# A change to a kernel

A Trainium2 kernel in raw Bass. Each change is traced through the code before it is run; then its result is given, and at the end why.

## The inputs

The reference program's inputs, by name, type and shape:

~~~text
x: float32 [32, 64, 256]
ctx_2048: float32 [32, 64, 256]
L0_attn_w_q: float32 [256, 2048]
L0_attn_b_q: float32 [2048]
L0_attn_w_k: float32 [256, 2048]
L0_attn_b_k: float32 [2048]
L0_attn_w_v: float32 [256, 2048]
L0_attn_b_v: float32 [2048]
L0_attn_w_o: float32 [2048, 256]
L0_attn_b_o: float32 [256]
L0_xattn_w: float32 [256]
L0_xattn_u: float32 [256]
L0_ffn_gate_w: float32 [16, 256]
L0_ffn_expert_up_w: float32 [16, 352, 256]
L0_ffn_expert_down_w: float32 [16, 256, 176]
L0_ffn_shared_up_w: float32 [704, 256]
L0_ffn_shared_down_w: float32 [256, 352]
L1_attn_Wq: float32 [256, 256]
L1_attn_Wk: float32 [256, 256]
L1_attn_Wv: float32 [256, 256]
L1_attn_Wout: float32 [256, 256]
L1_attn_lambda_q1: float32 [8]
L1_attn_lambda_k1: float32 [8]
L1_attn_lambda_q2: float32 [8]
L1_attn_lambda_k2: float32 [8]
L1_attn_rms_weight: float32 [16]
L1_xattn_decay: float32 []
L1_xattn_W_in: float32 [256, 256]
L1_xattn_b_in: float32 [256]
L1_xattn_W_out: float32 [256, 256]
L1_xattn_b_out: float32 [256]
L1_xattn_gamma: float32 [256]
L1_xattn_beta: float32 [256]
L1_ffn_weight: float32 [256, 256]
L1_ffn_rram_variation: float32 [256, 256]
~~~

## The kernel

This version passes the check below. Parts that the changes do not touch are left out, as marked.

~~~python
import numpy as np
import concourse.bass as bass
from concourse import mybir
from contextlib import ExitStack
BATCH, SEQ, DIM = 32, 64, 256
P = 128
KC = DIM // P
TOK = 256
NBLK = BATCH * SEQ // TOK
TC = TOK // P
BB = TOK // SEQ
NEG = -1e38
H0, D0 = 16, 128
GH = 4
# ... lines 15 to 49 left out
def attention_and_wkv(nc, x, ctx_ch, w_qkv, w_o, b_qkv, b_o, wkv_wu, ident_h, mask_h, x_mid):
# ... lines 51 to 55 left out
    with ExitStack() as st:
# ... lines 57 to 85 left out
        qk = sb("qk", [P, 2, GH, 2, TOK])
# ... lines 87 to 268 left out
        def _(pe):
# ... lines 270 to 300 left out
            def scores(n, par):
# ... lines 302 to 306 left out
                for c in range(TC):
                    for hh in range(GH):
                        for s in range(2):
                            t0 = c * P + s * SEQ
                            mm = nc.tensor.matmul(
                                p_score[SEQ * s:SEQ * s + SEQ, c * GH + hh, :],
                                qk[:, par, hh, 0, t0:t0 + SEQ], qk[:, par, hh, 1, t0:t0 + SEQ],
# ... lines 314 to 422 left out
        def _(act):
# ... lines 424 to 433 left out
            def copy_qk(n, g, hh, par):
# ... lines 435 to 438 left out
                for o in range(2):
                    ins = nc.scalar.activation(qk[:, par, hh, o, :],
# ... lines 441 to 732 left out
def experts_and_layer1(nc, x_mid, summary, w_up, w_down, gate, sel_h, w_qk, w_v, w_wo, lambdas,
# ... lines 734 to 739 left out
    with ExitStack() as st:
# ... lines 741 to 760 left out
        circ = sb("circ", [P, P])
# ... lines 762 to 768 left out
        xin = sb("xin", [P, TC, DIM])
        xres = sb("xres", [P, TC, DIM])
        xnm = sb("xnm", [P, TC, DIM])
        xtn = sb("xtn", [P, KC, TOK])
        xt_hi = sb("xt_hi", [P, KC, TOK], f32r)
        xt_lo = sb("xt_lo", [P, KC, TOK], f32r)
        silu = sb("silu", [P, 2, TOK])
        act_w = sb("act_w", [P, 2, 2, TOK])
        lg_t = sb("lg_t", [NEXP, TOK])
        lg = sb("lg", [P, TC, NEXP])
        r2 = sb("r2", [P, 5, TC])
        gpad = sb("gpad", [P, TC, 16])
        grep = sb("grep", [P, TC, 16])
        gtop = sb("gtop", [P, TC, 8])
        gsel = sb("gsel", [P, TC, 8])
        gmask = sb("gmask", [P, TC, 4])
        epad = sb("epad", [P, TC, 24])
        erep = sb("erep", [P, TC, 24])
        etop = sb("etop", [P, TC, 8])
        esel = sb("esel", [P, TC, 8])
        cw = sb("cw", [P, TC, NEXP])
        cw16 = sb("cw16", [P, TC, 3, 32], bf16)
        cw_t = sb("cw_t", [96, TOK], bf16)
        nstat = sb("nstat", [P, 5, TC, 6])
        nmv = sb("nmv", [P, 5, TC, 2])
        nrs = sb("nrs", [P, 5, TC])
        x3 = sb("x3", [P, TC, DIM])
        att = sb("att", [P, TC, DIM])
        xt1 = sb("xt1", [P, KC, TOK])
        bc = sb("bc", [P, TC, DIM])
        rope = sb("rope", [P, 2, TOK])
        q_bd = sb("q_bd", [P, 4, TC, P])
        UW = USUB * SEQ
        work = sb("work", [P, 5 * UW])
        k_bd = work[:, 0:2 * UW].rearrange("p (n a b) -> p n a b", n=2, b=SEQ)
        ex = work[:, 2 * UW:4 * UW].rearrange("p (n a b) -> p n a b", n=2, b=SEQ)
        k_st = work[:, 4 * UW:].rearrange("p (m c b) -> p m c b", m=4, b=SEQ)
        TW = 2 * KC * P
        stage = [work[:, n * 2 * TW:(n + 1) * 2 * TW] for n in range(2)]
        rmx = sb("rmx", [P, 2, USUB])
        rsm = sb("rsm", [P, USUB])
        rin = sb("rin", [P, 2, USUB])
        dif = sb("dif", [P, 2, USUB // 2 * SEQ])
        wt = sb("wt", [P, 2, 2, P])
        v_bd = sb("v_bd", [P, TC, 2, H1 // 2, 32])
        ss = sb("ss", [P, 2 * H1])
        ssr = sb("ssr", [P, 2 * H1])
        keep = sb("keep", [P, 2 * H1])
        xq = sb("xq", [P, TC, DIM], bf16)
        xq_t = sb("xq_t", [P, KC, TOK], bf16)
        xq_a = ex[:, 0, :, :].rearrange("p a b -> p (a b)")
        xq_b = ex[:, 1, :, :].rearrange("p a b -> p (a b)")
        sq = rope[:, :, :].rearrange("p a b -> p (a b)")
        att_t = rope
        x4 = wt[:, :, :, :].rearrange("p a b c -> p a (b c)")
        zn = dif
        p_g = pb("p_g", [P, 2, TOK])
        p_u = pb("p_u", [P, 2, TOK])
        p_c = pb("p_c", [P, 2, TOK])
        p_acc = pb("p_acc", [P, TC, DIM])
        p_s = [pb(f"p_s{n}", [P, 2 * TOK]) for n in range(2)]
        p_m = pb("p_m", [P, 2 * TOK])
        p_o = pb("p_o", [P, TC, DIM])
        names = """d_early f_done f_read f_chain g_read d_const d_w0 d_w1 d_x d_res d_bc d_out s_set set_chain const16 w_hi_done w_lo_done
            pre_done pre_read g_done u_done c_done tanh_done t_done a_done down_done x3_ready
            m_chain l_chain lnv0 lnv1 lnv2 lnv3 lnv4 lnr0 lnr1 lnr2 lnr3 lnr4 xn_ready xt_hi_done
            xt_split exg_done cw_ready n1_ready l_done l_read s_done s_read qk_ready
            kbd_ready inv1_ready scaled dif_ready pv_done o_read abs_done ss_ready
            ssr_ready att_ready xq_ready exp1_done""".split()
        S = {n: sem(n) for n in names}
        LAST = NBLK - 1
        NCONST = 13
        X_T, LG, LG_T, CW_T = range(4)
        NPRE = 4
        T1, VAL, CD, AT_T = 0, 1, 2, 2 + NUNIT
        NL = 3 + NUNIT
        XQ_T, FFN = range(2)
        NF = 2
        WOUT = 4 + NUNIT
        NS = 5 + NUNIT
# ... lines 849 to 858 stand in the diff
            7: [("pre_gate",), ("sum", 6), ("sum", 7), ("pv", 2), ("pv", 3), ("circ", 4), ("circ", 5)],
# ... lines 860 to 867 stand in the diff
            for a in SCHED[p]:
                if a[0] in ("qk", "score", "wout"):
                    SPOS[a] = len(SPOS)
        assert SPOS[("wout",)] == WOUT
        def sequence(i, parts, moe, stage_of, pre_of, end):
            for p in range(NPAIR):
                if "experts" in parts:
                    moe(i, p)
                for what, *args in SCHED[p]:
                    if what.startswith("pre_"):
                        if "prepare" in parts and what in pre_of:
                            pre_of[what](i + 1, *args)
                    elif what.startswith("f_"):
                        if "finish" in parts and what in stage_of:
                            stage_of[what](i - 2, *args)
                    elif "attend" in parts and what in stage_of:
                        stage_of[what](i - 1, *args)
            if "experts" in parts:
                end(i)
        FIRST, SECOND = {"experts", "prepare"}, {"experts", "prepare", "attend"}
        FULL = {"experts", "prepare", "attend", "finish"}
        FINAL = {"experts", "attend", "finish"}
        DRAIN = [{"attend", "finish"}, {"finish"}]
        PRE = [a for p in range(NPAIR) for a in SCHED[p] if a[0].startswith("pre_")]
        UT = [(u // 4, u // 2 % 2, u % 2) for u in range(NUNIT)]
        block = st.enter_context(nc.Block())
        @block.sync
        def _(sp):
            def weights(p):
                w = slice(2 * p, min(2 * p + 2, FT))
                n = (w.stop - w.start) * TW
                wait(sp, S["w_lo_done"], p - 1)
                sp.dma_start(stage[p % 2][:, 0:n], w_up[:, 2 * p * TW:2 * p * TW + n]
                             ).then_inc(S[f"d_w{p % 2}"], 16)
                sp.dma_start(down[:, w, :], w_down[:, w, :]).then_inc(S[f"d_w{p % 2}"], 16)
            sp.dma_start(xin[:, :, :], mid_blk[0]).then_inc(S["d_x"], 16)
            sp.dma_start(ident[:, :], ident_h).then_inc(S["d_early"], 16)
            sp.dma_start(gate_w[:, :, :], gate).then_inc(S["d_early"], 16)
            weights(0)
            sp.dma_start(sel[:, :, :], sel_h).then_inc(S["d_early"], 16)
            weights(1)
            sp.wait_ge(S["xn_ready"], 1)
            sp.dma_start(xin[:, :, :], mid_blk[1]).then_inc(S["d_x"], 16)
            sp.dma_start(xres[:, :, :], mid_blk[0]).then_inc(S["d_res"], 16)
            for p in range(2, NPAIR):
                weights(p)
            for dst, src in ((rope_t, rope_h), (bd_mask, bd_mask_h), (circ, circ_h), (mask16, mask_h),
                             (qk_w, w_qk), (v_w, w_v), (wo_w, w_wo), (rms_c, rms_col)):
                sp.dma_start(dst.ap(), src).then_inc(S["d_const"], 16)
            sp.dma_start(gamma_r[:, :], gamma.partition_broadcast(P)).then_inc(S["d_const"], 16)
            sp.dma_start(beta_r[:, :], beta.partition_broadcast(P)).then_inc(S["d_const"], 16)
            sp.dma_start(lam[:, :, :].rearrange("p a b -> p (a b)"),
                         lambdas.partition_broadcast(P)).then_inc(S["d_const"], 16)
            sp.dma_start(att[:, :, :], w_ffn[:, 0]).then_inc(S["d_const"], 16)
            sp.dma_start(xt1[:, :, :], w_ffn[:, 1]).then_inc(S["d_const"], 16)
            def residual(i):
                sp.wait_ge(S["x3_ready"], i)
                sp.dma_start(xres[:, :, :], mid_blk[i]).then_inc(S["d_res"], 16)
            def store(b):
                sp.wait_ge(S["f_read"], NF * (b + 1))
                sp.dma_start(out_blk[b], bc[:, :, :]).then_inc(S["d_out"], 16)
            def load(i):
                sp.wait_ge(S["xn_ready"], i)
                sp.dma_start(xin[:, :, :], mid_blk[i]).then_inc(S["d_x"], 16)
            def summary_load(b):
                wait(sp, S["d_out"], 16 * b)
                for s in range(2):
                    sp.dma_start(bc[SEQ * s:SEQ * s + SEQ, :, :],
                                 sum_blk[b][s].partition_broadcast(SEQ)).then_inc(S["d_bc"], 16)
            residual(1)
            load(2)
            summary_load(0)
            with sp.Fori(2, LAST) as i:
                residual(i)
                store(i - 2)
                load(i + 1)
                summary_load(i - 1)
            residual(LAST)
            for i in range(LAST, NBLK + 2):
                store(i - 2)
                if i <= NBLK:
                    summary_load(i - 1)
            sp.wait_ge(S["d_out"], 16 * NBLK)
        @block.gpsimd
        def _(pool):
            pool.memset(half[:, :], -0.5).then_inc(S["s_set"], 1)
            pool.memset(q_bd[:, :, :, :], 0.0).then_inc(S["s_set"], 1)
            pool.memset(v_bd[:, :, :, :, :], 0.0).then_inc(S["s_set"], 1)
            pool.memset(cw16[:, :, :, :], 0.0).then_inc(S["s_set"], 1)
            pool.memset(gpad[:, :, :], -1.0).then_inc(S["s_set"], 1)
            pool.memset(gsel[:, :, :], -1.0).then_inc(S["s_set"], 1)
            pool.memset(epad[:, :, :], -1.0).then_inc(S["s_set"], 1)
            pool.memset(esel[:, :, :], -1.0).then_inc(S["s_set"], 1)
            pool.wait_ge(S["s_set"], 8)
            pool.memset(cw16[:, :, 0, NEXP:NEXP + 1], 1.0).then_inc(S["s_set"], 1)
            def power(n, b):
                pool.wait_ge(S[f"lnv{n}"], b + 1)
                pool.tensor_tensor(nrs[:, n, :], nmv[:, n, :, 1], half[:, 0:TC], ALU.pow
                                   ).then_inc(S[f"lnr{n}"], 1)
            def spread_keys(b, u):
                m, hf, c = UT[u]
                if u % 4 == 0:
                    pool.wait_ge(S["qk_ready"], 4 * b + (2 if m == 0 else 4))
                    if u == 0:
                        wait(pool, S["d_const"], 16 * NCONST)
                if u >= 2:
                    pool.wait_ge(S["s_done"], NS * b + SPOS[("score", u - 2)] + 1)
                else:
                    wait(pool, S["s_done"], NS * b)
                pool.tensor_tensor(
                    k_bd[:, u % 2, :, :],
                    k_st[:, 2 * m + hf, c, :].unsqueeze(1).broadcast_to([P, USUB, SEQ]),
                    bd_mask[:, :].unsqueeze(2).broadcast_to([P, USUB, SEQ]), ALU.mult
                ).then_inc(S["kbd_ready"], 1)
            def scale(b, u):
                pool.wait_ge(S["inv1_ready"], NUNIT * b + u + 1)
                if u >= 2:
                    pool.wait_ge(S["l_done"], NL * b + CD + u - 1)
                else:
                    wait(pool, S["l_done"], NL * b)
                    wait(pool, S["xq_ready"], b)
                pool.tensor_tensor(ex[:, u % 2, :, :], ex[:, u % 2, :, :],
                                   rin[:, u % 2, :].unsqueeze(2).broadcast_to([P, USUB, SEQ]),
                                   ALU.mult).then_inc(S["scaled"], 1)
                pool.wait_ge(S["scaled"], NUNIT * b + u + 1)
                pool.tensor_tensor(dif[:, u % 2, :].rearrange("p (a b) -> p a b", b=SEQ),
                                   ex[:, u % 2, 0:USUB:2, :], ex[:, u % 2, 1:USUB:2, :], ALU.add
                                   ).then_inc(S["dif_ready"], 1)
            def rms(b):
                pool.wait_ge(S["ss_ready"], b + 1)
                pool.tensor_tensor(ssr[:, :], ss[:, :], half[:, :], ALU.pow).then_inc(S["ssr_ready"], 1)
            def sum_stage(b, u):
                scale(b, u)
            def moe(i, p):
                pass
            stages = {"norm1": lambda b: power(1, b), "keys": spread_keys, "sum": sum_stage,
                      "rms": rms, "f_norm_z": lambda b: power(2, b), "f_norm_y": lambda b: power(3, b),
                      "f_norm_x": lambda b: power(4, b)}
            pres = {"pre_norm": lambda b: power(0, b)}
            def end(i):
                pass
            power(0, 0)
            sequence(0, FIRST, moe, stages, pres, end)
            sequence(1, SECOND, moe, stages, pres, end)
            with pool.Fori(2, LAST) as i:
                sequence(i, FULL, moe, stages, pres, end)
            sequence(LAST, FINAL, moe, stages, pres, end)
            for n in range(2):
                sequence(NBLK + n, DRAIN[n], moe, stages, pres, end)
        @block.tensor
        def _(pe):
            tenant = {"last": None}
            def split3(out, l_hi, l_lo, r_hi, r_lo, start, stop):
                nc.tensor.matmul(out, l_hi, r_hi, start=start, stop=False, skip_group_check=True)
                nc.tensor.matmul(out, l_hi, r_lo, start=False, stop=False, skip_group_check=True)
                return nc.tensor.matmul(out, l_lo, r_hi, start=False, stop=stop, skip_group_check=True)
            def bank_free():
                if tenant["last"] is not None:
                    pe.wait_ge(*tenant["last"])
# ... lines 1027 to 1060 left out
            def pre_cw(b):
# ... lines 1062 to 1115 left out
            def qk(b, n):
                m, which = n // 2, n % 2
                pe.wait_ge(S["l_read"], NL * b + T1 + 1)
                bank = s_bank(b, SPOS[("qk", n)])
# ... lines 1120 to 1125 left out
            def val(b):
# ... lines 1127 to 1132 left out
            def score(b, u):
                m, hf, c = UT[u]
                pe.wait_ge(S["kbd_ready"], NUNIT * b + u + 1)
                bank = s_bank(b, SPOS[("score", u)])
# ... lines 1137 to 1141 left out
            def circ_stage(b, u):
                pe.wait_ge(S["dif_ready"], NUNIT * b + u + 1)
                bank_free()
                for q in range(2):
                    mm = nc.tensor.matmul(p_m[:, q * P:q * P + P], dif[:, u % 2, q * P:q * P + P],
                                          circ[:, :], start=True, stop=True)
# ... lines 1148 to 1164 left out
            def wout(b):
# ... lines 1166 to 1192 left out
            stages = {"t1": t1, "qk": qk, "val": val, "score": score, "circ": circ_stage, "pv": pv,
                      "at": attn_t, "wout": wout, "f_xqt": xq_transpose, "f_ffn": ffn}
            pres = {"pre_xt": pre_xt, "pre_gate": pre_gate, "pre_soft": pre_soft, "pre_cw": pre_cw}
            pe.wait_ge(S["d_early"], 16 * 3)
            for what, in PRE:
                if what == "pre_cw":
# ... lines 1199 to 1212 left out
        def _(act):
# ... lines 1214 to 1225 left out
            def pre_cw(b):
# ... lines 1227 to 1245 left out
            def val(b):
# ... lines 1247 to 1255 left out
            def exp1(b, u):
                act.wait_ge(S["s_read"], NS * b + SPOS[("score", u)] + 1)
# ... lines 1258 to 1275 left out
            stages = {"t1": t1, "val": val, "score": exp1, "circ": circ_copy, "rms": rms, "at": at_copy}
            pres = {"pre_xt": pre_xt, "pre_gate": pre_gate, "pre_soft": pre_soft, "pre_cw": pre_cw}
# ... lines 1278 to 1306 left out
        def _(dve):
# ... lines 1308 to 1324 left out
            chains = {}
            def pre_norm(b):
# ... lines 1327 to 1329 left out
                chains["m"] = Chain(dve, S["m_chain"], b, M_STEPS)
                norm(chains["m"], 0, b, xin, xnm, "xn_ready")
            def pre_soft(b):
                ch = chains["m"]
# ... lines 1334 to 1339 left out
            def pre_top(b):
                ch = chains["m"]
# ... lines 1342 to 1384 left out
            def pre_cw(b):
# ... lines 1386 to 1396 left out
                dve.wait_ge(S["u_done"], n + 1)
                dve.wait_ge(S["g_read"], n + 1)
                wait(dve, S["down_done"], NPAIR * i + max(p - 1, 0))
                a = act_w[:, p % 2, 0:w, :]
                nc.vector.tensor_tensor(a, p_u[:, 0:w, :], silu[:, 0:w, :], ALU.mult
                                        ).then_inc(S["t_done"], 1)
                dve.wait_ge(S["c_done"], n + 1)
                dve.wait_ge(S["t_done"], n + 1)
                nc.vector.tensor_tensor(a, p_c[:, 0:w, :], a, ALU.mult).then_inc(S["a_done"], 1)
            def end(i):
                dve.wait_ge(S["down_done"], NPAIR * (i + 1))
                dve.wait_ge(S["d_res"], 16 * (i + 1))
                wait(dve, S["s_read"], NS * i)
                nc.vector.tensor_tensor(x3[:, :, :], p_acc[:, :, :], xres[:, :, :], ALU.add
                                        ).then_inc(S["x3_ready"], 1)
            def norm1(b):
                dve.wait_ge(S["x3_ready"], b + 1)
                wait(dve, S["n1_ready"], b)
                wait(dve, S["l_done"], NL * b)
                chains["l"] = Chain(dve, S["l_chain"], b, L_STEPS)
                norm(chains["l"], 1, b, x3, att, "n1_ready")
            def qk(b, n):
                ch = chains["l"]
                m, which = n // 2, n % 2
                dve.wait_ge(S["s_done"], NS * b + SPOS[("qk", n)] + 1)
                if n == 0:
                    wait(dve, S["s_done"], NS * b)
                else:
                    dve.wait_ge(S["qk_ready"], 4 * b + n)
                dst = rope[:, :, :].rearrange("p o (b t) -> p o b t", t=SEQ)
                bank = p_s[SPOS[("qk", n)] % 2][:, :].rearrange("p (o b t) -> p o b t", o=2, t=SEQ)
                for o in range(2):
                    ins = nc.vector.tensor_tensor(
                        dst[:, o], bank[:, o],
                        rope_t[:, o, :].unsqueeze(1).broadcast_to([P, BB, SEQ]), ALU.mult)
                    if o == 0:
                        ch.also(ins)
                ins.then_inc(S["s_read"], 1)
                dve.wait_ge(S["s_read"], NS * b + SPOS[("qk", n)] + 1)
                if which:
                    wait(dve, S["kbd_ready"], NUNIT * b)
                for hf in range(2):
                    for s in range(2):
                        rows, to = slice(SEQ * hf, SEQ * hf + SEQ), slice(SEQ * s, SEQ * s + SEQ)
                        src = rope[:, :, :].rearrange("p o (c s t) -> p o c s t", c=TC, s=2)
                        o_ap = (k_st[to, 2 * m + hf, :, :] if which
                                else q_bd[to, 2 * m + hf, :, SEQ * s:SEQ * s + SEQ])
                        ins = nc.vector.tensor_tensor(o_ap, src[rows, 0, :, s, :],
                                                      src[rows, 1, :, s, :], ALU.add)
                        if not (hf and s):
                            ch.also(ins)
                ins.then_inc(S["qk_ready"], 1)
            def score(b, u):
                ch = chains["l"]
                dve.wait_ge(S["s_done"], NS * b + SPOS[("score", u)] + 1)
                if u < 2:
                    wait(dve, S["xq_ready"], b)
                wait(dve, S["dif_ready"], NUNIT * b + max(u - 1, 0))
                bank = p_s[SPOS[("score", u)] % 2][:, :].rearrange("p (a b) -> p a b", b=SEQ)
                ch(nc.vector.tensor_reduce(rmx[:, u % 2, :], bank, AX.X, ALU.max))
                nc.vector.tensor_tensor(ex[:, u % 2, :, :], bank,
                                        rmx[:, u % 2, :].unsqueeze(2).broadcast_to([P, USUB, SEQ]),
                                        ALU.subtract).then_inc(S["s_read"], 1)
            def sums(b, u):
                ch = chains["l"]
                dve.wait_ge(S["exp1_done"], NUNIT * b + u + 1)
                wait(dve, S["scaled"], NUNIT * b + max(u - 1, 0))
                ch(nc.vector.tensor_reduce(rsm[:, :], ex[:, u % 2, :, :], AX.X, ALU.add))
                ch(nc.vector.reciprocal(rin[:, u % 2, :], rsm[:, :]))
                nc.vector.tensor_scalar(rin[:, u % 2, 1:USUB:2], rin[:, u % 2, 1:USUB:2],
                                        neg_lam[:, 0:1], None, ALU.mult).then_inc(S["inv1_ready"], 1)
            def rms(b):
                ch = chains["l"]
                dve.wait_ge(S["abs_done"], b + 1)
                ch(nc.vector.tensor_scalar(sq, sq, SUM_LIMIT ** 0.5, None, ALU.min))
                ch(nc.vector.tensor_tensor(sq, sq, sq, ALU.mult))
                ch(nc.vector.tensor_reduce(ss[:, :], sq.rearrange("p (h e) -> p h e", e=16),
                                           AX.X, ALU.add))
                ch.also(nc.vector.tensor_scalar(keep[:, :], ss[:, :], SUM_LIMIT, None, ALU.is_lt))
                ch(nc.vector.tensor_scalar(ss[:, :], ss[:, :], SUM_LIMIT, RMS_SCALE ** -2 / 16,
# ... lines 1477 to 1482 stand in the diff
                a3 = att[:, :, :].rearrange("p c (h e) -> p (c h) e", e=16)
                nc.vector.tensor_tensor(a3, a3, ssr[:, :].unsqueeze(2).broadcast_to([P, 2 * H1, 16]),
                                        ALU.mult).then_inc(S["att_ready"], 1)
            def wout(b):
                dve.wait_ge(S["s_done"], NS * b + WOUT + 1)
                nc.vector.tensor_tensor(x4, x3[:, :, :],
                                        p_s[WOUT % 2][:, :].rearrange("p (c d) -> p c d", c=TC),
                                        ALU.add).then_inc(S["s_read"], 1)
                chains["l"].end()
            def norm_z(b):
                chains["f"] = ch = Chain(dve, S["f_chain"], b, F_STEPS)
                dve.wait_ge(S["s_read"], NS * b + WOUT + 1)
                norm(ch, 2, b, x4, zn, None)
                dve.wait_ge(S["d_bc"], 32 * (b + 1))
                ch(nc.vector.tensor_tensor(zn[:, :, :], zn[:, :, :], bc[:, :, :], ALU.add))
            def norm_y(b):
                ch = chains["f"]
                norm(ch, 3, b, zn, zn, None)
                ch(nc.vector.tensor_tensor(zn[:, :, :], zn[:, :, :],
                                           gamma_r[:, :].unsqueeze(1).broadcast_to([P, TC, DIM]), ALU.mult))
                ch(nc.vector.tensor_tensor(zn[:, :, :], zn[:, :, :],
                                           beta_r[:, :].unsqueeze(1).broadcast_to([P, TC, DIM]), ALU.add))
                ch(nc.vector.tensor_tensor(x4, x4, zn[:, :, :], ALU.add))
            def norm_x(b):
                ch = chains["f"]
                norm(ch, 4, b, x4, zn, None)
                flat = zn[:, :, :].rearrange("p a b -> p (a b)")
                ch.also(nc.vector.tensor_scalar(xq_a, flat, TH_X, SC_X, ALU.is_gt, ALU.mult))
                ch(nc.vector.tensor_scalar(xq_b, flat, -TH_X, SC_X, ALU.is_lt, ALU.mult))
                nc.vector.tensor_tensor(xq[:, :, :].rearrange("p a b -> p (a b)"), xq_a, xq_b,
                                        ALU.subtract).then_inc(S["xq_ready"], 1)
                ch.end()
            def xq_copy(b):
                dve.wait_ge(S["f_done"], NF * b + XQ_T + 1)
                nc.vector.tensor_copy(xq_t[:, :, :].rearrange("p a b -> p (a b)"),
                                      p_m[:, :].bitcast(bf16)[:, 0:KC * TOK]
                                      ).then_inc(S["f_read"], 1)
            def ffn(b):
                dve.wait_ge(S["f_done"], NF * b + FFN + 1)
# ... lines 1522 to 1528 stand in the diff
                dve.wait_ge(S["d_const"], 16 * NCONST)
                ch = Chain(dve, S["set_chain"], 0, 0)
                ch(nc.vector.tensor_tensor(lam[:, 0:2, :], lam[:, 0:2, :], lam[:, 2:4, :], ALU.mult))
                ch(nc.vector.tensor_reduce(lam_s[:, 0:2], lam[:, 0:2, :], AX.X, ALU.add))
                dve.wait_ge(S["const16"], 2)
                ch(nc.vector.tensor_tensor(neg_lam[:, :], lam_s[:, 3:4], lam_s[:, 2:3], ALU.subtract))
                ch(nc.vector.tensor_scalar(neg_lam[:, :], neg_lam[:, :], -LAMBDA_INIT, None, ALU.add))
                ch(nc.vector.tensor_scalar(wo_w[:, :, :], wo_w[:, :, :], rms_c[:, 0:1], 1.0 - LAMBDA_INIT,
                                           ALU.mult, ALU.mult))
                w, r = att[:, :, :], dif[:, :, :]
                ch.also(nc.vector.tensor_scalar(r, w, TH_W, SC_W, ALU.is_gt, ALU.mult))
                ch(nc.vector.tensor_scalar(w, w, -TH_W, SC_W, ALU.is_lt, ALU.mult))
                ch(nc.vector.tensor_tensor(r, r, w, ALU.subtract))
                ch(nc.vector.tensor_tensor(r, r, xt1[:, :, :], ALU.add))
                for n in range(3):
                    ch(nc.vector.tensor_copy(ffn_w[:, n, :, :], r))
                    if n < 2:
                        ch(nc.vector.tensor_tensor(r, r, ffn_w[:, n, :, :], ALU.subtract))
            def weights_lo(p):
                dve.wait_ge(S["w_hi_done"], p + 1)
                w = slice(2 * p, min(2 * p + 2, FT))
                nc.vector.tensor_tensor(up_lo[:, w].rearrange("p a b c d -> p (a b c d)"),
                                        stage[p % 2][:, 0:(w.stop - w.start) * TW],
                                        up_hi[:, w].rearrange("p a b c d -> p (a b c d)").bitcast(f32),
                                        ALU.subtract).then_inc(S["w_lo_done"], 1)
            def moe_first(i, p):
                moe(i, p)
                if p + 2 < NPAIR:
                    weights_lo(p + 2)
            dve.wait_ge(S["s_set"], 9)
            for what, in PRE:
                if what in pres:
                    pres[what](0)
                if what in ("pre_soft", "pre_top"):
                    weights_lo(0 if what == "pre_soft" else 1)
            sequence(0, FIRST, moe_first, stages, pres, end)
            constants()
            sequence(1, SECOND, moe, stages, pres, end)
            with dve.Fori(2, LAST) as i:
                sequence(i, FULL, moe, stages, pres, end)
            sequence(LAST, FINAL, moe, stages, pres, end)
            for n in range(2):
                sequence(NBLK + n, DRAIN[n], moe, stages, pres, end)
def summaries(nc, ctx_tok, decay, reverse, seq_of, w_in, b_in, w_out, b_out, ident_h, summary):
    f32 = mybir.dt.float32
    ALU, ACT, AX = mybir.AluOpType, mybir.ActivationFunctionType, mybir.AxisListType
    NTILE = BATCH * SEQ // P
    with ExitStack() as st:
        def sb(name, shape, dt=f32):
            return st.enter_context(nc.sbuf_tensor("c_" + name, shape, dt))
        def sem(name):
            return st.enter_context(nc.semaphore("c_" + name))
        ctx = sb("ctx", [P, NTILE, DIM])
        lhs = sb("lhs", [P, NTILE, BATCH])
        rev = sb("rev", [P, SEQ])
        ident = sb("ident", [P, P])
        win = sb("win", [P, KC, DIM])
        wout = sb("wout", [P, KC, DIM])
        bias_in = sb("bias_in", [BATCH, DIM])
        bias_out = sb("bias_out", [BATCH, DIM])
        dk = sb("dk", [P, 2])
        kk = sb("kk", [P, SEQ])
        one = sb("one", [P, SEQ])
        g = sb("g", [P, SEQ])
        coeff = sb("coeff", [P, 1])
        total = sb("total", [P, 1])
        rows = sb("rows", [BATCH, DIM])
        cols = sb("cols", [P, KC, BATCH])
        p_sum = st.enter_context(nc.psum_tensor("c_p_sum", [BATCH, 2 * DIM], f32))
        p_t = st.enter_context(nc.psum_tensor("c_p_t", [P, 4 * P], f32))
        d_small, d_ctx, d_bias, d_sum = sem("d_small"), sem("d_ctx"), sem("d_bias"), sem("d_sum")
        ones_set, exp_done, chain = sem("ones_set"), sem("exp_done"), sem("chain")
        weighed, sum_done, rows_ready = sem("weighed"), sem("sum_done"), sem("rows_ready")
        t_done, cols_ready = sem("t_done"), sem("cols_ready")
        block = st.enter_context(nc.Block())
        @block.sync
        def _(sp):
            sp.dma_start(dk[:, 0:1], decay.partition_broadcast(P)).then_inc(d_small, 16)
            sp.dma_start(rev[:, :], reverse).then_inc(d_small, 16)
            sp.dma_start(lhs[:, :, :], seq_of).then_inc(d_small, 16)
# ... lines 1609 to 1611 left out
            sp.dma_start(wout[:, :, :], w_out).then_inc(d_bias, 16)
# ... lines 1613 to 1651 left out
        def _(pe):
# ... lines 1653 to 1659 left out
            for n in range(2):
# ... lines 1661 to 1667 left out
                for k in range(KC):
                    mm = nc.tensor.matmul(p_sum[:, half * DIM:half * DIM + DIM], cols[:, k, :],
                                          (win, wout)[n][:, k, :], start=k == 0, stop=k == KC - 1)
                mm.then_inc(sum_done, 1)
C_INS = ["ctx_tok", "decay", "reverse", "seq_of", "w_in", "b_in", "w_out", "b_out", "ident"]
B_INS = ["w_up", "w_down", "gate", "sel", "w_qk", "w_v", "w_wo", "lambdas", "rms_col", "gamma",
         "beta", "w_ffn", "rope", "bd_mask", "circ", "ident", "mask1"]
A_INS = ["x", "ctx_ch", "w_qkv", "w_o", "b_qkv", "b_o", "wkv_wu", "ident", "mask"]
def lay_out(inputs):
# ... lines 1677 to 1717 left out
    qk = [f["L1_attn_Wq"], f["L1_attn_Wq"][:, swap], f["L1_attn_Wk"], f["L1_attn_Wk"][:, swap]]
    put("w_qk", np.stack([rows(a) for a in qk], axis=1))
# ... lines 1720 to 1736 left out
    circ = (filt * np.cos(2 * np.pi * k * d[:, :, None] / SEQ)).sum(-1) / SEQ
    put("circ", np.kron(np.eye(2), circ).astype(np.float32))
# ... lines 1739 to 1764 left out
~~~

## The check

Each version is built for the chip and then run in the instruction-level simulator with its race detector on. The run must end, and the outputs must be finite and agree with the reference within bounds. A version can fail by a data race, a semaphore race, a deadlock, NaN or inf, wrong values, a read of memory that it has not written, or a refusal by the build. The simulator fills memory that was never written with NaN and refuses most reads of bytes that still belong to an earlier tile. The race detector takes semaphore waits and drains, with what follows from them, as order. Queue order serves between TensorE's matmuls and transposes, except in the row-tile case below; on another engine it does not order a compute instruction's write after an earlier compute instruction's read, whatever the distance. It also counts as data races, when nothing orders them, two engines on one PSUM bank and 32-partition quadrant, reads included; two matmuls from different row tiles of one tiling mode into one bank and quadrant; and two Pool instructions in which different Q7 cores both read or both write the same 16 partitions, the cores being counted from each operand's start partition. A wait on an engine's compute instruction covers its earlier compute instructions. Most reads of SBUF or PSUM bytes last written under another tensor's name are refused, padding included.

## Change 1, to the kernel above

~~~diff
--- before.py
+++ after.py
@@ -849,10 +849,10 @@
         SCHED = {
             0: [("norm1",), ("f_norm_z",)],
             1: [("t1",), ("f_norm_y",)],
-            2: [("f_norm_x",), ("qk", 0), ("qk", 1), ("val",), ("keys", 0), ("keys", 1)],
-            3: [("f_xqt",), ("score", 0), ("score", 1), ("qk", 2), ("qk", 3), ("keys", 2), ("keys", 3)],
-            4: [("f_ffn",), ("sum", 0), ("sum", 1), ("score", 2), ("score", 3), ("keys", 4), ("keys", 5)],
-            5: [("pre_norm",), ("sum", 2), ("sum", 3), ("circ", 0), ("circ", 1),
+            2: [("qk", 0), ("qk", 1), ("val",), ("keys", 0), ("keys", 1), ("f_norm_x",)],
+            3: [("qk", 2), ("qk", 3), ("score", 0), ("score", 1), ("keys", 2), ("keys", 3)],
+            4: [("f_xqt",), ("sum", 0), ("sum", 1), ("score", 2), ("score", 3), ("keys", 4), ("keys", 5)],
+            5: [("pre_norm",), ("sum", 2), ("f_ffn",), ("sum", 3), ("circ", 0), ("circ", 1),
                 ("score", 4), ("score", 5), ("keys", 6), ("keys", 7)],
             6: [("pre_xt",), ("sum", 4), ("sum", 5), ("pv", 0), ("pv", 1), ("circ", 2), ("circ", 3),
                 ("score", 6), ("score", 7)],
@@ -860,8 +860,8 @@
             8: [("pre_soft",), ("pv", 4), ("pv", 5), ("circ", 6), ("circ", 7)],
             9: [("pre_top",), ("pv", 6), ("pv", 7)],
             10: [("rms",)],
-            11: [("at",)],
-            12: [("pre_cw",), ("wout",)],
+            11: [("rms_end",)],
+            12: [("pre_cw",), ("at",), ("wout",)],
         }
         SPOS = {}
         for p in range(NPAIR):
@@ -1477,6 +1477,8 @@
                                            ALU.min, ALU.mult))
                 nc.vector.tensor_scalar(ss[:, :], ss[:, :], 1e-5, None, ALU.add
                                         ).then_inc(S["ss_ready"], 1)
+            def rms_end(b):
+                ch = chains["l"]
                 dve.wait_ge(S["ssr_ready"], b + 1)
                 ch(nc.vector.tensor_tensor(ssr[:, :], ssr[:, :], keep[:, :], ALU.mult))
                 dve.wait_ge(S["o_read"], b + 1)
@@ -1522,7 +1524,7 @@
                 nc.vector.tensor_tensor(bc[:, :, :], p_m[:, :].rearrange("p (c d) -> p c d", c=TC),
                                         x4, ALU.add).then_inc(S["f_read"], 1)
             stages = {"norm1": norm1, "qk": qk, "score": score, "sum": sums, "rms": rms,
-                      "wout": wout, "f_norm_z": norm_z, "f_norm_y": norm_y, "f_norm_x": norm_x,
+                      "rms_end": rms_end, "wout": wout, "f_norm_z": norm_z, "f_norm_y": norm_y, "f_norm_x": norm_x,
                       "f_xqt": xq_copy, "f_ffn": ffn}
             pres = {"pre_norm": pre_norm, "pre_soft": pre_soft, "pre_top": pre_top, "pre_cw": pre_cw}
             def constants():
~~~

### Trace

1. The hunks in order.
 - SCHED pairs 2 to 5: `f_norm_x` moves behind `qk 0`, `qk 1`, `val`, `keys 0`, `keys 1`. `qk 2/3` precede `score 0/1`. `f_xqt` moves from pair 3 to 4, and `f_ffn` from 4 to 5, between `sum 2` and `sum 3`. Touched: SPOS, `p_s`, `s_done`, `s_read`, `p_m`, `f_done`, `f_read`, `ex`, `dif`, `wt`.
 - SCHED pairs 11 and 12: `rms_end` takes pair 11, and `at` moves behind `pre_cw` in pair 12 (`p_m`, `l_done`, `l_read`, `att`, `rope`).
 - DVE `rms` is cut after `ss_ready`; the rest becomes `rms_end` (`ssr`, `keep`, `att`).
 - The DVE stage table gains `rms_end`.

2. SPOS. The new order is qk0=0, qk1=1, qk2=2, qk3=3, score0..7=4..11, wout=12. With eight units WOUT is 4+8=12, so `assert SPOS[("wout",)] == WOUT` holds and NS=13 is unchanged. PE and DVE both walk SCHED, so `s_done` and `s_read` rise in that same order. Banks are `SPOS % 2`: qk2 bank 0, qk3 bank 1, score0 bank 0. All printed users index through SPOS, or through WOUT, which the assert ties to it. The body of `s_bank` is left out; it receives the position as an argument.

3. Do early `qk 2/3` overwrite live operands? `qk(b,2)` writes `q_bd` at m=1, while scores 0 to 3 read m=0. Block b-1's readers of m=1 ended under `wait(dve, S["s_done"], NS * b)` at n=0. `qk(b,3)` writes `k_st[to, 2 * m + hf]` with m=1, while keys 0 to 3 read m=0; the previous block's key reads close on `wait(dve, S["kbd_ready"], NUNIT * b)`. `rope` is rewritten by qk2 only after `dve.wait_ge(S["qk_ready"], 4 * b + n)`, which covers qk1's reads.

4. Can pair 3 stall? PE reaches qk2 after DVE has read qk0's bank, and that read precedes `norm_x` on DVE. Score0 needs `kbd_ready` 8b+1; Pool's keys 0 waits `qk_ready` 4b+2, given by DVE's qk1, also before `norm_x`. Keys 2 waits `s_done` 13b+4+1, which is score0. That score needs qk2 read, and DVE's qk2 needs no later key. There is no cycle.

5. `f_norm_x` placed later. DVE now waits in `norm_x` for Pool's `power(4)`, which stands behind keys 0 and 1. Those need `s_done` 13b, `qk_ready` 4b+2 and constants, all met without DVE passing `norm_x`. It uses `xq_a`/`xq_b`, that is `ex[:,0]` and `ex[:,1]`. With i=2: `norm_x(0)` raises `xq_ready` to 1, and `score(1,0)` in pair 3 asks `wait(dve, S["xq_ready"], b)` with b=1. It is met, since pair 2 precedes pair 3. A middle i=5 gives 4 against 4.
 Are old `ex` users finished when `norm_x` writes? `norm1(b)` waits `l_done` NL*b, so all circ units of b-1 ended, hence their `dif_ready`, hence Pool's reads of `ex`. In the last drain no norm1 runs; there `norm_z` waits `s_read` NS*b+13. PE's wout follows every circ of that block, and each circ waits its `dif_ready`, so it is covered.
 `dif` is `zn`: Pool's `scale(b,0)` has `wait(pool, S["xq_ready"], b)` before it writes `dif`.

6. `f_xqt` in pair 4. DVE pair 4 runs `xq_copy`, sum 0, sum 1, score 2, score 3; PE runs f_xqt, score 2, score 3. PE needs `xq_ready` from pair 2. No consumer precedes its producer. `xq` is next rewritten by the following `norm_x`, after DVE has waited `f_done` NF*b+XQ_T+1 in `xq_copy`.

7. `f_ffn` in pair 5: is there a cycle with Pool? DVE order is pre_norm, sum 2, ffn, sum 3, score 4, score 5. DVE's sum 2 needs `scaled` 8b+1, from Pool's sum 0 in pair 4. Pool's `scale(b,2)` needs `l_done` NL*b+2+1, the first circ. PE's circ 0 stands after f_ffn and calls `bank_free()`, so it can need `f_read` from DVE's ffn. DVE's ffn needs only PE's f_ffn, not Pool's sum 2. DVE's sum 3 needs `scaled` 8b+2, Pool's sum 1 of pair 4. `pre_norm` needs Pool's `power(0)`, behind keys 4 and 5; those need scores 2 and 3 done, which PE issues in pair 4. The chain runs out.

8. Is `x4` lost? `x4` is a view of `wt`, which the hybrid stage circ fills through an ACT copy (body left out). ffn reads `x4` in pair 5. In PE's list the `p_m` user before circ 0 is f_ffn, since scores use `p_s` and `sum` has no PE stage. `pe.wait_ge(*tenant["last"])` in `bank_free` is then the wait for the ffn read, the tenant being kept in traced order by lines left out. ACT can copy circ 0 only after that matmul, so DVE's read of `x4` is ordered first. This is the same neighbour pair as before the change. `bc` is stored on `f_read` NF*(b+1), still ffn's increment.

9. `rms` split. DVE `rms` ends with `ss_ready`; Pool's `rms` waits only that and raises `ssr_ready`; DVE's moe 11 comes between. `keep` was written before a later chained step, and `rms_end` also waits `ssr_ready`, which follows from `ss_ready` and so covers it. `rms_end` takes `ch = chains["l"]`, made in the same sequence by `norm1` and ended in `wout`, so the step total is unchanged. Its name starts with neither `pre_` nor `f_`, so it runs under "attend" with b=i-1. PE, ACT and Pool lack the key and skip it through `what in stage_of`.

10. `at` after `pre_cw`. PE's `at` needs `att_ready` from pair 11 on DVE; DVE's pair 12 is pre_cw, wout. `cw_ready` also comes from DVE before wout. The ACT and PE orders agree: pre_cw, at. `l_done` positions stay T1, VAL, circ, AT_T, because `at` is still last.

11. Suspicion: at the loop's back edge the last `p_m` tenant was `pre_cw`; now it is `at`. The loop code and any reset of `tenant` are left out. Could `t1` of the next trip overwrite `p_m` while ACT still copies `at`, if its wait names only `pre_read` or a stale count? PE's `wout(b)` consumes `att_t`, which ACT writes from that very `p_m` data. Its body is left out, but it cannot read `att_t` correctly without a wait on ACT's copy. That wait precedes the next `t1` on PE and therefore also frees `p_m`. The `pre_cw` data is freed by `at`'s own bank check within the trip. So the back edge is at least as tightly ordered as before, whatever the hidden reset names. With FINAL, no `pre_cw` exists and the same argument serves.

12. `rope` aliases. `sq` is read by DVE in rms, and `att_t` is written by ACT after `att_ready`, which is later. The next `qk 0` rewrites `rope` after `s_done` NS*b, which includes wout's read. `x3` is rewritten in `end(i)` after `s_read` NS*i, wout's own increment.

13. Weighing. No fault was found: counts follow SPOS, no operand or buffer is new, and every moved stage keeps its guard. The riskiest new access is `t1` on `p_m` directly after `at` as last tenant; wout's dependence on `att_t` closes it. The next is `x4` in the later ffn, closed by `bank_free` before circ 0. What remains is hidden code in the PE loop and in `s_bank`. The forecast is a pass.

Verdict before the run: it passes the check (chance of passing: 85 in 100).

### Result

The version deadlocked.

~~~text
DeadlockException: Deadlock detected!
simulate(): machine quiescent with 14 timeline(s) still parked — deadlock:
  Core 0: SP waits for DVE, DVE waits for SP.
  The program has branches, so an instruction said to be still to come may never run.
  Core 0: SP is stuck at I-9883 (FusedRegOps, just before kernel.py:928): b_f_read (Sem162) is 1 and must be >= 2. DVE I-8788 (TensorCopy, kernel.py:1519) adds 1 on each pass of its loop, and DVE is stuck in that loop at I-8850; 7 more instructions would add to it.
  Core 0: DVE is stuck at I-8850 (RegisterAlu, just before kernel.py:1310): b_d_x (Sem168) is 48 and must be >= 64. SP I-4291 (DMACopy, kernel.py:931) would add 16, but comes 4 instructions after I-9883, where SP is stuck.
  Core 0: ACT is stuck at I-7573 (EventSemaphore, just before kernel.py:1265): b_l_done (Sem205) is 13 and must be >= 14. PE I-5850 (Matmult, kernel.py:1039) adds 1 on each pass of its loop, and PE is stuck in that loop at I-6102; 32 more instructions would add to it.
  Core 0: PE is stuck at I-6102 (Matmult, kernel.py:1146): b_f_read (Sem162) is 1 and must be >= 2. DVE I-8788 (TensorCopy, kernel.py:1519) adds 1 on each pass of its loop, and DVE is stuck in that loop at I-8850; 7 more instructions would add to it.
  Core 0: PL is stuck at I-4468 (TensorTensor, kern
~~~

## Trying a fix

The message shows a ring between SP and DVE in the first loop trip, i=2. SP's `store(0)` waits for `f_read` 2 and sees 1, the increment of `xq_copy(0)`. DVE's `pre_norm(3)` waits for `d_x` 64 and sees 48, from loads 0 to 2. The missing 16 is SP's `load(3)`, behind that store. Moving `f_ffn` to pair 5 behind `pre_norm` closed the ring; it stood in pair 4. PE's circ 0 waits for the same `f_read` 2, and ACT for `l_done` 14 behind it; the Pool line is cut. A repair must let the load start without the ffn. Moving `f_ffn` ahead of `pre_norm` would also do, but swapping SP's two calls keeps the new schedule. The final SP loop has no loads and needs no mending.

~~~diff
--- before.py
+++ after.py
@@ -940,6 +940,6 @@
             with sp.Fori(2, LAST) as i:
                 residual(i)
+                load(i + 1)
                 store(i - 2)
-                load(i + 1)
                 summary_load(i - 1)
             residual(LAST)
~~~

`load(i + 1)` needs only `xn_ready` i+1, raised by the previous trip's `pre_norm(i)`, so SP issues it before waiting on the ffn. DVE then passes `pre_norm` and sum 2 and reaches the ffn, which frees SP and PE. The load writes `xin`, the store reads `bc`, and their semaphores differ; no count or space total changes. `summary_load` still follows the store. The remaining risk is a later fault at the back edge or in left-out bodies, which the early stop hid. Chance of passing: 87 in 100.

The patched version passed the check.

The run confirms that the swap ends the ring and that no later fault shows in the check; the patched version was not run on a chip. It cures the fault and gives up no line of change 1. "A repair must let the load start without the ffn" is false: moving `f_ffn` ahead of `pre_norm`, untested here, frees the ffn instead. "No loads" holds for `load`, but the final loop does call `summary_load`.

## Why change 1 failed

An instruction queued behind an unmet wait is not issued, so a load can depend on a stage of another engine through the store in front of it. The rule comes from the code and the message. Before the change `f_ffn` stood in pair 4, ahead of `pre_norm`, so the store was released first. These are the kernel's own semaphore waits, so a chip would hang too (not run).

The trace in hindsight. Step 7 went wrong. It examined the very swap, but stated that "`pre_norm` needs Pool's `power(0)`" and ended "The chain runs out", without asking who loads `xin`. No step followed the order of the SP queue, although step 8 noted that `bc` is stored on ffn's increment.

The printed code shows both halves: `norm(chains["m"], 0, b, xin, xnm, "xn_ready")` reads `xin`, and the SP loop of the failing version places `load(i + 1)` behind `store(i - 2)`, whose wait is `NF * (b + 1)`. The `d_x` wait itself is not printed, but a correct read of `xin` requires that load.

Step 13's "every moved stage keeps its guard" missed the order of waits across queues. Its "What remains is hidden code in the PE loop and in `s_bank`" is false too: the SP queue, whose lines are printed, had not been checked. Step 10's ordering and the SPOS count of step 2 agree with the code.

To carry over. When a stage moves past another on one engine, follow the increments of both to the DMA queue as well, and check that no load needed by the stage now first stands behind a store that waits for the stage now second.
